# Reordered schedule of the shared PSUM bank's uses within a round

A Trainium2 kernel in raw Bass, reviewed for correctness before it was run.

## The reference

~~~python
import numpy as np
import jax
import jax.numpy as jnp
def _softmax(x, axis=-1):
    return jax.nn.softmax(x, axis=axis)
def _gelu(x):
    return jax.nn.gelu(x, approximate=True)
def _silu(x):
    return jax.nn.silu(x)
def _sigmoid(x):
    return jax.nn.sigmoid(x)
def _layernorm(x, axis=-1, eps=1e-05):
    m = jnp.mean(x, axis=axis, keepdims=True)
    v = jnp.var(x, axis=axis, keepdims=True)
    return (x - m) / jnp.sqrt(v + eps)
def _scatter_add(tgt, idx, src, axis=0):
    return tgt.at[idx].add(src)
def _segment_sum(src, seg, n):
    return jax.ops.segment_sum(src, seg, n)
kernel_name = 'mk_adj_ffn_d1_adj_r2_5cd2df'
def setup_inputs(seed: int=0):
    np.random.seed(seed)
    _w = jnp.asarray
    def _rec_inputs():
        import jax
        import jax.numpy as jnp
        _gk = jax.random.key(seed)
        x = -0.0005207 + 1.001 * jax.random.normal(jax.random.fold_in(_gk, 1), (8, 1024, 128), jnp.float32)
        _a = jax.random.bernoulli(jax.random.fold_in(_gk, 2), 0.015625, (1024, 1024))
        _a = jnp.logical_or(_a, jnp.swapaxes(_a, -1, -2))
        _a = jnp.logical_or(_a, jnp.eye(1024, dtype=bool))
        adj = _a.astype(jnp.int32)
        return (x, adj)
    x, adj = _rec_inputs()
    def _L0_gnn_setup():
        import jax, jax.numpy as jnp
        import numpy as np
        import math
        CHUNK = 128
        NUM_HEADS = 4
        EPS = 1e-05
        key = jax.random.key(seed)
        ks = jax.random.split(key, 12)
        B, N, F = (4, 1024, 128)
        x = jax.random.normal(ks[0], (B, N, F), dtype=jnp.float32)
        adj_matrix = jax.random.randint(ks[1], (N, N), 0, 2, dtype=jnp.int32)
        s = 1.0 / math.sqrt(F)
        Wq = jax.random.normal(ks[2], (F, F), dtype=jnp.float32) * s
        bq = jnp.zeros((F,), dtype=jnp.float32)
        Wk = jax.random.normal(ks[3], (F, F), dtype=jnp.float32) * s
        bk = jnp.zeros((F,), dtype=jnp.float32)
        Wv = jax.random.normal(ks[4], (F, F), dtype=jnp.float32) * s
        bv = jnp.zeros((F,), dtype=jnp.float32)
        Wo = jax.random.normal(ks[5], (F, F), dtype=jnp.float32) * s
        bo = jnp.zeros((F,), dtype=jnp.float32)
        gamma = jnp.ones((F,), dtype=jnp.float32)
        beta = jnp.zeros((F,), dtype=jnp.float32)
        return {'x': x, 'adj_matrix': adj_matrix, 'Wq': Wq, 'bq': bq, 'Wk': Wk, 'bk': bk, 'Wv': Wv, 'bv': bv, 'Wo': Wo, 'bo': bo, 'gamma': gamma, 'beta': beta}
    _L0_gnn_all = _L0_gnn_setup()
    _L0_gnn_in = {k: v for k, v in _L0_gnn_all.items() if k in ('Wq', 'bq', 'Wk', 'bk', 'Wv', 'bv', 'Wo', 'bo', 'gamma', 'beta')}
    del _L0_gnn_all
    def _L0_ffn_setup():
        import jax, jax.numpy as jnp
        import numpy as np
        B, S, D, E, H, K = (4, 2048, 128, 8, 256, 2)
        key = jax.random.key(seed)
        ks = jax.random.split(key, 6)
        x = jax.random.normal(ks[0], (B, S, D), jnp.float32)
        Wg = jax.random.normal(ks[1], (D, E), jnp.float32) * 0.02
        bg = jnp.zeros((E,), jnp.float32)
        W1 = jax.random.normal(ks[2], (E, D, H), jnp.float32) * 0.02
        b1 = jnp.zeros((E, H), jnp.float32)
        W2 = jax.random.normal(ks[3], (E, H, D), jnp.float32) * 0.02
        b2 = jnp.zeros((E, D), jnp.float32)
        return {'x': x, 'Wg': Wg, 'bg': bg, 'W1': W1, 'b1': b1, 'W2': W2, 'b2': b2}
    _L0_ffn_all = _L0_ffn_setup()
    _L0_ffn_in = {k: v for k, v in _L0_ffn_all.items() if k in ('Wg', 'bg', 'W1', 'b1', 'W2', 'b2')}
    del _L0_ffn_all
    return {'x': x, 'adj': adj, 'L0_gnn_Wq': _L0_gnn_in['Wq'], 'L0_gnn_bq': _L0_gnn_in['bq'], 'L0_gnn_Wk': _L0_gnn_in['Wk'], 'L0_gnn_bk': _L0_gnn_in['bk'], 'L0_gnn_Wv': _L0_gnn_in['Wv'], 'L0_gnn_bv': _L0_gnn_in['bv'], 'L0_gnn_Wo': _L0_gnn_in['Wo'], 'L0_gnn_bo': _L0_gnn_in['bo'], 'L0_gnn_gamma': _L0_gnn_in['gamma'], 'L0_gnn_beta': _L0_gnn_in['beta'], 'L0_ffn_Wg': _L0_ffn_in['Wg'], 'L0_ffn_bg': _L0_ffn_in['bg'], 'L0_ffn_W1': _L0_ffn_in['W1'], 'L0_ffn_b1': _L0_ffn_in['b1'], 'L0_ffn_W2': _L0_ffn_in['W2'], 'L0_ffn_b2': _L0_ffn_in['b2']}
def reference(x, adj, L0_gnn_Wq, L0_gnn_bq, L0_gnn_Wk, L0_gnn_bk, L0_gnn_Wv, L0_gnn_bv, L0_gnn_Wo, L0_gnn_bo, L0_gnn_gamma, L0_gnn_beta, L0_ffn_Wg, L0_ffn_bg, L0_ffn_W1, L0_ffn_b1, L0_ffn_W2, L0_ffn_b2):
    import jax
    import jax.numpy as jnp
    def _L0_gnn_ref(x, adj_matrix, Wq, bq, Wk, bk, Wv, bv, Wo, bo, gamma, beta):
        import jax, jax.numpy as jnp
        import numpy as np
        import math
        CHUNK = 128
        NUM_HEADS = 4
        EPS = 1e-05
        B, N, Fin = x.shape
        H = NUM_HEADS
        Dout = Wq.shape[0]
        Dh = Dout // H
        Nc = N // CHUNK
        q = (x @ Wq.T + bq).reshape(B, N, H, Dh).transpose(0, 2, 1, 3)
        k = (x @ Wk.T + bk).reshape(B, N, H, Dh).transpose(0, 2, 1, 3)
        v = (x @ Wv.T + bv).reshape(B, N, H, Dh).transpose(0, 2, 1, 3)
        kc = k.reshape(B, H, Nc, CHUNK, Dh)
        vc = v.reshape(B, H, Nc, CHUNK, Dh)
        scores = jnp.einsum('bhnd,bhjcd->bhnjc', q, kc) / jnp.sqrt(jnp.asarray(Dh, dtype=q.dtype))
        scores = jnp.clip(scores, -10.0, 10.0)
        mask = adj_matrix.reshape(N, Nc, CHUNK)[None, None]
        scores = jnp.where(mask == 0, jnp.asarray(-10.0, scores.dtype), scores)
        attn = jax.nn.softmax(scores, axis=-1)
        ctx = jnp.einsum('bhnjc,bhjcd->bhnd', attn, vc)
        ctx = ctx.transpose(0, 2, 1, 3).reshape(B, N, Dout)
        out = ctx @ Wo.T + bo
        out = out + x
        mu = jnp.mean(out, axis=-1, keepdims=True)
        var = jnp.mean(jnp.square(out - mu), axis=-1, keepdims=True)
        out = (out - mu) * jax.lax.rsqrt(var + EPS) * gamma + beta
        return out
    def _L0_ffn_ref(x, Wg, bg, W1, b1, W2, b2):
        import jax, jax.numpy as jnp
        import numpy as np
        B, S, D, E, H, K = (4, 2048, 128, 8, 256, 2)
        Bv, Sv, Dv = x.shape
        gate_scores = x @ Wg + bg
        _, idx = jax.lax.top_k(gate_scores, K)
        mask = jax.nn.one_hot(idx, E, dtype=x.dtype).sum(axis=-2)
        xf = x.reshape(-1, Dv)
        mf = mask.reshape(-1, E)
        h = jax.nn.gelu(jnp.einsum('td,edh->teh', xf, W1) + b1[None], approximate=False)
        y = jnp.einsum('teh,ehd->ted', h, W2) + b2[None]
        out = jnp.einsum('ted,te->td', y, mf)
        return out.reshape(Bv, Sv, Dv)
    x = x + _L0_gnn_ref(_layernorm(x, axis=-1), adj, L0_gnn_Wq, L0_gnn_bq, L0_gnn_Wk, L0_gnn_bk, L0_gnn_Wv, L0_gnn_bv, L0_gnn_Wo, L0_gnn_bo, L0_gnn_gamma, L0_gnn_beta)
    x = x + _L0_ffn_ref(_layernorm(x, axis=-1), L0_ffn_Wg, L0_ffn_bg, L0_ffn_W1, L0_ffn_b1, L0_ffn_W2, L0_ffn_b2)
    return x
_drawn_inputs = setup_inputs
def setup_inputs(seed=0):
    import zlib
    import numpy as np
    out = dict(_drawn_inputs(seed))
    spreads = {'L0_gnn_bq': (0.0, 0.1),
     'L0_gnn_bk': (0.0, 2.0),
     'L0_gnn_bv': (0.0, 0.1),
     'L0_gnn_bo': (0.0, 0.279),
     'L0_gnn_gamma': (1.0, 0.2),
     'L0_gnn_beta': (0.0, 0.1),
     'L0_ffn_bg': (0.0, 0.1),
     'L0_ffn_b1': (0.0, 0.574),
     'L0_ffn_b2': (0.0, 0.1)}
    factors = {}
    for name, (base, spread) in spreads.items():
        noise = np.random.default_rng([zlib.crc32(name.encode()), seed]).standard_normal(out[name].shape)
        drawn = base * np.exp(spread * noise) if base else spread * noise
        out[name] = jnp.asarray(drawn.astype(out[name].dtype))
    for name, factor in factors.items():
        out[name] = (out[name] * factor).astype(out[name].dtype)
    return out
~~~

## The kernel before

This version deadlocked:

~~~text
DeadlockException: Deadlock detected!
simulate(): machine quiescent with 7 timeline(s) still parked — deadlock:
  core 0 I-1098: parked on SemWait { wait: SyncWait { sync_type: semaphore, id: 175, ant_name: Some("hidden_ready"), wait_mode: sem_ge_imm, wait_value: Some(8), wait_reg: None }, receive_overhead_ns: 12 }
  core 0 I-236: parked on SemWait { wait: SyncWait { sync_type: semaphore, id: 158, ant_name: Some("xnbo_ready"), wait_mode: sem_ge_imm, wait_value: Some(6), wait_reg: None }, receive_overhead_ns: 0 }
  core 0 I-4966: parked on SemWait { wait: SyncWait { sync_type: semaphore, id: 111, ant_name: Some("score_ready"), wait_mode: sem_ge_imm, wait_value: Some(77), wait_reg: None }, receive_overhead_ns: 4 }
  core 0 I-7508: parked on SemWait { wait: SyncWait { sync_type: semaphore, id: 122, ant_name: Some("shared_filled"), wait_mode: sem_ge_imm, wait_value: Some(23), wait_reg: None }, receive_overhead_ns: 7 }
  core 0 I-7510: parked on DeviceAcquire { device: Engine { engine: DVE, component: WAIT_STAGE }, role: OTHER, parts: DeviceParts { mask: 65535, mode: 0 } }
  core 0 I-9184: parked on SemWait { wait: SyncWait { sync_type: semaphore, id: 117, ant_name: Some("z_inverted"), wait_mode: sem_ge_imm, wait_value: Some(9), wait_reg: None }, receive_overhead_ns: 35 }
  core 0 I-9186: parked on DeviceAcquire { device: Engine { engine: Pool, component: WAIT_STAGE }, role: OTHER, parts: DeviceParts { mask: 65535, mode: 0 } }
  Core 0: PE waits for ACT, ACT waits for PE.
[cut]
~~~

Parts that the change does not touch are left out, as marked.

~~~python
from contextlib import ExitStack
import numpy as np
import concourse.bass as bass
from concourse import mybir
F32 = mybir.dt.float32
F32R = mybir.dt.float32r
BF16 = mybir.dt.bfloat16
I32 = mybir.dt.int32
U32 = mybir.dt.uint32
ALU = mybir.AluOpType
ACT = mybir.ActivationFunctionType
P = 128
BATCH, SEQ, D = 8, 1024, 128
HEADS, DH = 4, 32
EXPERTS, HIDDEN = 8, 256
BLOCK = 512
TILES = BLOCK // P
BLOCKS = BATCH * SEQ // BLOCK
CHUNKS = SEQ // P
STEPS = CHUNKS * HEADS // 2
SQUARES = BLOCK // DH
SLICES = EXPERTS * HIDDEN // P
BURST = SLICES // 2
HALF = TILES
E_RING = 4
LN_EPS = 1e-5
SCORE_SCALE = 1.0 / float(np.sqrt(DH))
P_LOW = float(np.exp(np.float32(-10.0)))
P_HIGH = float(np.exp(np.float32(10.0)))
CONTEXT_LAG, TURN_LAG = 3, 4
PART_RING = 4
BURST_BANK = (0, 1, 2, 0, 1, 2, 1, 2)
BURST_BEFORE = (None, None, None, 0, 1, 2, 4, 5)
Y_BANK = (0, 1, 0, 2) * 2
FIRST, LAST = -3, BLOCKS + 2
LOOP_FROM, LOOP_TO = 5, 12
SHARED = [(0, "xnT", 2), (1, "x2T", -2), (2, "k", 2), (3, "gate", -2), (4, "v", 2), (5, "b2", -2),
          (6, "q", 2), (7, "proj", -1)]
AT = {name: at for at, name, _ in SHARED}
OFFSET = {name: d for _, name, d in SHARED}
class Round:
    def __init__(self, i, c):
        self.i, self.c = i, c
        self.loop = not isinstance(i, int)
        self.u = None if self.loop else 2 * i + c
    def lin(self, per, add):
        return 2 * per * self.i + (per * self.c + add)
    def par(self, d=0):
        return (self.c + d) % 2
    def twos(self, d, per, add=0):
        return per * self.i + (per * ((self.c + d) // 2 + 1) + add)
    def has(self, d):
        return self.loop or 0 <= self.u + d < BLOCKS
    def has_pair(self, s, d=0):
        return self.loop or 0 <= STEPS * self.u + s + d < STEPS * BLOCKS
    def chunk(self, s, lag):
        if (s - lag) % 2 or not self.has_pair(s, -lag):
            return None
        return (0 if s >= lag else -1), (s - lag) % STEPS // 2
    def next(self):
        return Round(self.i, self.c + 1)
    def previous(self):
        return Round(self.i, self.c - 1)
    def scored_early(self, s):
        return (s == BURST and self.has(-2)) or (s == 0 and self.has(-3))
    def upto(self, step, back=0):
        def count(u):
            return sum(1 for r in range(FIRST, u + 1) for at, _, d in SHARED
                       if 0 <= r + d < BLOCKS and (r < u or at <= step))
        if not self.loop:
            return count(self.u - back)
        per = len(SHARED)
        return self.lin(per, count(LOOP_FROM) - per * LOOP_FROM - per * back)
    def shared(self, name, back=0):
        return self.upto(AT[name], back)
SPLIT_AT = ((-2, 6), (-2, 7), (-1, 5), (-1, 7))
def ln_steps(u):
    if u.loop or u.u > 1:
        return 8, 8, 8, 8
    if u.u >= 0:
        return 8, 9, 11, 13
    return 3, 3, 3, 3
def third_now(u, s):
    if not u.loop and u.u <= 2:
        return (u.u, s) == (1, 14)
    return s == 0 and u.has(-2)
def need(eng, sem, value):
    if isinstance(value, int) and value <= 0:
        return
    eng.wait_ge(sem, value)
def rounds(eng, body):
    for u in range(FIRST, LOOP_FROM):
        body(Round(u // 2, u % 2))
    with eng.Fori((LOOP_FROM - 1) // 2, LOOP_TO // 2) as i:
        body(Round(i, 1))
        body(Round(i, 2))
    for u in range(LOOP_TO + 1, LAST + 1):
        body(Round(u // 2, u % 2))
def graph_transformer_layer(nc, x, adjT, wqT, bq, wkT, bk, wvT, bv, woT, bo, gamma, beta,
                            wg, bg, w1, b1T, w2, b2, out):
    ctx = ExitStack()
    with ctx:
        def sb(name, shape, dt=F32):
            return ctx.enter_context(nc.sbuf_tensor(name, shape, dt))
        def sem(name):
            return ctx.enter_context(nc.semaphore(name))
        def sem2(name):
            return [sem(f"{name}_{k}") for k in range(2)]
        def by_block(ap):
            return ap.rearrange("(v t p) d -> v p t d", t=TILES, p=P)
        x_blocks = by_block(x.rearrange("b n d -> (b n) d"))
        out_blocks = by_block(out.rearrange("b n d -> (b n) d"))
        scratch = nc.dram_tensor("xn_plus_bo_scratch", (BLOCKS, P, TILES, D), F32).ap()
        q_scratch = nc.dram_tensor("q_scratch", (2, P, BLOCK), F32).ap()
        k_scratch = nc.dram_tensor("k_scratch", (2, P, BLOCK), F32).ap()
        ident = sb("ident", [P, P])
        top = sb("top", [P, CHUNKS, SEQ])
        top_i = top[:].bitcast(I32)
        w_hi = sb("w_hi", [P, 4, D], F32R)
        w_lo = sb("w_lo", [P, 4, D], F32R)
        wg_hi_lo = sb("wg_hi_lo", [P, 2, EXPERTS], F32R)
        w1_hi = sb("w1_hi", [P, SLICES * P], F32R)
        w1_lo = sb("w1_lo", [P, SLICES * P], F32R)
        w2_sb = sb("w2_sb", [P, SLICES, D])
        b2_parts = [sb(f"b2_part{k}", [P, TILES * D], BF16) for k in range(3)]
        b1_sb = sb("b1_sb", [P, SLICES])
        bq_sb = sb("bq_sb", [P, 1])
        bk_sb = sb("bk_sb", [P, 1])
        rows = sb("rows", [P, 4, D])
        bv_row, bo_row, gamma_row, beta_row = (rows[:, k:k + 1, :].to_broadcast([P, TILES, D]) for k in range(4))
        bg_row = sb("bg_row", [P, 1, EXPERTS])
        expert_no = sb("expert_no", [P, 1, EXPERTS])
        minus_half = sb("minus_half", [P, TILES])
        k_stack = sb("k_stack", [P, HEADS, SEQ], F32R)
        q_stack = [sb(f"q_stack{k}", [P, HEADS, BLOCK], F32R) for k in range(2)]
        v_sb = sb("v_sb", [P, CHUNKS, D])
        one_column = sb("one_column", [P, 2, DH])
        probs = sb("probs", [P, E_RING, 2, BLOCK])
        ctx_part = sb("ctx_part", [P, PART_RING, SQUARES, DH])
        z_part = sb("z_part", [P, SQUARES, DH])
        z_inv = sb("z_inv", [P, 2, SQUARES, 1])
        ctx_sum = sb("ctx_sum", [P, 2, SQUARES, DH])
        x_in = sb("x_in", [P, TILES, D])
        xn = sb("xn", [P, TILES, D])
        xnbo = sb("xnbo", [P, TILES, D])
        xnT_hi = sb("xnT_hi", [P, BLOCK], F32R)
        xnT_lo = sb("xnT_lo", [P, BLOCK], F32R)
        q_hi = sb("q_hi", [P, BLOCK], F32R)
        q_lo = sb("q_lo", [P, BLOCK], F32R)
        k_hi = [sb(f"k_hi{k}", [P, BLOCK], F32R) for k in range(2)]
        k_lo = [sb(f"k_lo{k}", [P, BLOCK], F32R) for k in range(2)]
        v_new = [sb(f"v_new{k}", [P, HALF, D]) for k in range(2)]
        ctxT = sb("ctxT", [P, BLOCK])
        ctxT_hi = sb("ctxT_hi", [P, BLOCK], F32R)
        ctxT_lo = sb("ctxT_lo", [P, BLOCK], F32R)
        x_post = sb("x_post", [P, TILES, D])
        xnbo_post = sb("xnbo_post", [P, TILES, D])
        res = sb("res", [P, TILES, D])
        x2 = sb("x2", [P, TILES, D])
        xn2 = sb("xn2", [P, TILES, D])
        xn2T_hi = sb("xn2T_hi", [P, BLOCK], F32R)
        xn2T_lo = sb("xn2T_lo", [P, BLOCK], F32R)
        gates = sb("gates", [P, TILES, EXPERTS])
        best = sb("best", [P, TILES, 8])
        best_at = sb("best_at", [P, TILES, 8], U32)
        is_second = sb("is_second", [P, TILES, EXPERTS])
        gate_lo = sb("gate_lo", [P, TILES, EXPERTS])
        chosen = sb("chosen", [P, 2, TILES, EXPERTS])
        chosen_turn = sb("chosen_turn", [P, TILES * EXPERTS])
        chosenT = sb("chosenT", [P, TILES * EXPERTS], BF16)
        hidden = sb("hidden", [P, BURST, BLOCK])
        y_part = sb("y_part", [P, 2, TILES, D])
        y_sum = sb("y_sum", [P, 2, TILES, D])
        primed = sb("primed", [P, 1])
        def bank(name):
            return ctx.enter_context(nc.psum_tensor(name, [P, BLOCK], F32))
        scores_ps = [bank(f"scores_ps{k}") for k in range(2)]
        ctx_ps = bank("ctx_ps")
        z_ps = bank("z_ps")
        y_ps = bank("y_ps")
        shared_ps = bank("shared_ps")
        hidden_ps = [bank("hidden_ps0"), bank("hidden_ps1"), shared_ps]
        expert_ps = [hidden_ps[0], hidden_ps[1], y_ps]
        proj_loaded = sem("proj_loaded")
        rows_loaded = sem("rows_loaded")
        experts_loaded = sem("experts_loaded")
        adj_loaded = sem("adj_loaded")
        zeroed = sem("zeroed")
        passed = sem("passed")
        pool_consts = sem("pool_consts")
        split_hi = sem("split_hi")
        weights_split = sem("weights_split")
        top_raw = sem("top_raw")
        top_ready = sem("top_ready")
        score_ready = sem("score_ready")
        exp_done = sem("exp_done")
        probs_ready = sem("probs_ready")
        ctx_ready = sem("ctx_ready")
        ctx_turned = sem("ctx_turned")
        z_turned = sem("z_turned")
        z_inverted = sem("z_inverted")
        ctx_scaled = sem("ctx_scaled")
        ctx_added = sem("ctx_added")
        ctxT_ready = sem("ctxT_ready")
        ctxT_split = sem("ctxT_split")
        shared_filled = sem("shared_filled")
        shared_drained = sem("shared_drained")
        hi_ready = {n: sem(f"hi_ready_{n}") for n in ("xnT", "q", "k", "ctxT", "x2T")}
        x_loaded = sem("x_loaded")
        post_loaded = sem2("post_loaded")
        xnbo_stored = sem2("xnbo_stored")
        q_saved = sem("q_saved")
        k_saved = sem("k_saved")
        q_copied = sem("q_copied")
        k_copied = sem2("k_copied")
        v_copied = sem2("v_copied")
        y_stored = sem2("y_stored")
        ln = {}
        for n in ("first", "second", "third"):
            ln[n] = dict(stats=sb(f"ln_stats_{n}", [P, TILES, 6]), mv=sb(f"ln_mv_{n}", [P, TILES, 2]),
                         rstd=sb(f"ln_rstd_{n}", [P, TILES]), s_stats=sem(f"ln_stats_ready_{n}"),
                         s_mv=sem(f"ln_mv_ready_{n}"), s_eps=sem(f"ln_eps_added_{n}"),
                         s_rstd=sem(f"ln_rstd_ready_{n}"), s_out=sem(f"ln_out_ready_{n}"))
        xnbo_ready = sem("xnbo_ready")
        x_beta_ready = sem("x_beta_ready")
        res_ready = sem("res_ready")
        res_scaled = sem("res_scaled")
        x2_ready = sem("x2_ready")
        gate_lo_ready = sem("gate_lo_ready")
        best_ready = sem("best_ready")
        best_at_ready = sem("best_at_ready")
        ranks_ready = sem("ranks_ready")
        chosen_ready = sem("chosen_ready")
        turn_ready = sem("turn_ready")
        chosen_turned = sem("chosen_turned")
        b2_zeroed = sem("b2_zeroed")
        b2_loaded = sem("b2_loaded")
        b2_split = sem("b2_split")
# ... lines 239 to 251 left out
        W_Q, W_K, W_V, W_O = range(4)
        KEYS = HALF * P
        block = ctx.enter_context(nc.Block())
        @block.sync
        def _(sp):
# ... lines 257 to 304 left out
            def load_b2():
                sp.wait_ge(b2_zeroed, 1)
                for g in range(P // DH):
                    for t in range(TILES):
                        at = DH * g + EXPERTS * t
                        sp.dma_start(b2_stage[at:at + EXPERTS, t * D:(t + 1) * D], b2).then_inc(b2_loaded, 16)
            def body(u):
                copy = u.has(1) and (u.loop or u.u >= 1)
# ... lines 313 to 346 left out
        def _(pe):
            def fill(name, u, emit):
                (need_apart if name == "b2" else need)(pe, shared_drained, u.shared(name) + (-1))
                if name in ("xnT", "x2T") and u.has(-3):
                    need(pe, hidden_ready, u.lin(SLICES, -2 * SLICES))
                if name == "b2":
                    need_apart(pe, hidden_ready, u.lin(SLICES, BURST - 2 * SLICES))
                emit().then_inc(shared_filled, 1)
# ... lines 355 to 362 left out
            def shared_use(name, u):
                if name == "xnT":
                    need(pe, ln["first"]["s_out"], u.lin(1, 3))
                    fill(name, u, lambda: transposes(xn))
# ... lines 367 to 371 left out
                elif name == "v":
# ... lines 373 to 378 left out
                    fill(name, u, emit)
                elif name == "proj":
                    need(pe, ctxT_split, u.lin(1, 0))
                    def emit():
# ... lines 383 to 387 left out
                    fill(name, u, emit)
                elif name == "x2T":
                    need(pe, ln["third"]["s_out"], u.lin(1, -1))
                    fill(name, u, lambda: transposes(xn2))
                elif name == "gate":
                    def emit():
                        for t in range(TILES):
# ... lines 395 to 400 left out
                    fill(name, u, emit)
                elif name == "b2":
                    need_apart(pe, chosen_turned, u.lin(1, -1))
                    need(pe, b2_split, 3)
# ... lines 405 to 475 left out
            def body(u):
                for s in range(STEPS):
# ... lines 478 to 487 left out
                    if before_burst(u, s):
                        of, at = (u, BURST) if s < BURST else (u.next(), 0)
                        if of.has_pair(at):
                            both_scores(of, at)
                    for at, name, d in SHARED:
                        if at == s and u.has(d):
                            shared_use(name, u)
# ... lines 495 to 499 left out
        def _(act):
# ... lines 501 to 538 left out
            def body(u):
                for s in range(STEPS):
# ... lines 541 to 553 left out
                    if s == 5 and u.has(-1):
                        if u.has(-2):
                            need(act, shared_filled, u.shared("proj", back=1))
                        need(act, ctxT_ready, u.lin(1, 0))
                        nc.scalar.activation(ctxT_hi[:], ctxT[:], ACT.Copy).then_inc(hi_ready["ctxT"], 1)
                    for at, name, d in SHARED:
                        if at != s or not u.has(d):
                            continue
                        b = u.par(d)
                        if name == "xnT":
                            hi_part(u, name, xnT_hi[:], [(shared_filled, u.shared("q", back=1) if u.has(1) else 0)])
                        elif name == "q":
                            hi_part(u, name, q_hi[:], [(q_copied, u.lin(64, 64 * d))], bq_sb[:, 0:1])
                        elif name == "k":
                            hi_part(u, name, k_hi[b][:], [(k_copied[b], u.twos(d - 2, 64))], bk_sb[:, 0:1])
                        elif name == "x2T":
                            hi_part(u, name, xn2T_hi[:], [(hidden_pre, u.lin(SLICES, -2 * SLICES))])
                    if s in (BURST - 1, STEPS - 1) and u.has(-2):
# ... lines 572 to 574 left out
        def _(dve):
# ... lines 576 to 637 left out
            def drain(u, name):
                ps3 = shared_ps[:].rearrange("p (t d) -> p t d", t=TILES)
                if name == "xnT":
                    lo_part(u, name, xnT_lo[:], xnT_hi[:])
                elif name == "q":
# ... lines 643 to 646 left out
                elif name == "v":
# ... lines 648 to 650 left out
                    dve.tensor_tensor(v_new[b][:], ps3, bv_row, ALU.add).then_inc(shared_drained, 1)
                elif name == "proj":
                    filled(u, name)
                    need(dve, post_loaded[u.par(-1)], u.twos(-1, 32))
                    need(dve, x2_ready, u.lin(1, -1))
                    dve.tensor_tensor(res[:], ps3, xnbo_post[:], ALU.add).then_inc(shared_drained, 1)
                elif name == "x2T":
                    lo_part(u, name, xn2T_lo[:], xn2T_hi[:])
                elif name == "gate":
                    filled(u, name)
                    n = u.lin(1, -1)
# ... lines 662 to 683 left out
                    if u.has(-3):
                        need(dve, shared_filled, u.shared("b2", back=1))
                    dve.transpose(chosen_turn[:], c.rearrange("p t e -> p (t e)")).then_inc(turn_ready, 1)
                    dve.wait_ge(turn_ready, n)
                    dve.tensor_copy(chosenT[:], chosen_turn[:]).then_inc(chosen_turned, 1)
                elif name == "b2":
                    filled(u, name)
                    need(dve, y_stored[u.par(-2)], u.twos(-4, 16))
# ... lines 692 to 696 left out
            def body(u):
                for s in range(STEPS):
# ... lines 699 to 714 left out
                    if u.has_pair(s, -1):
                        probabilities(u, s)
                    for at, name, d in SHARED:
                        if at == s - 1 and u.has(d):
                            drain(u, name)
# ... lines 720 to 735 left out
                    if third_now(u, s):
                        n = u.lin(1, -1 if s == 0 else 0)
                        need(dve, x2_ready, n)
                        statistics(ln["third"], x2, n)
                        need(dve, shared_filled, u.shared("x2T", back=1) if u.has(-3) else 0)
                        normalise(ln["third"], xn2, x2, n)
                    at = ln_steps(u)
                    if s == at[0] and u.has(-1):
                        dve.wait_ge(shared_drained, u.shared("proj"))
                        statistics(ln["second"], res, u.lin(1, 0))
                    if s == at[1] and u.has(3):
# ... lines 747 to 750 left out
                    if s == at[3] and u.has(3):
                        need(dve, shared_filled, u.shared("xnT") if u.has(2) else 0)
                        need(dve, xnbo_ready, u.lin(1, 3))
                        normalise(ln["first"], xn, x_in, u.lin(1, 4))
            rounds(dve, body)
        @block.gpsimd
        def _(pool):
# ... lines 758 to 792 left out
            def add_expert(u, e, back):
                need(pool, y_masked, u.lin(EXPERTS, e + 1 - back * EXPERTS))
                need(pool, y_added, u.lin(EXPERTS, e - back * EXPERTS))
                if e == 0:
                    need(pool, shared_drained, u.shared("b2"))
                dst = y_sum[:, u.par(-back), :, :]
                nc.gpsimd.tensor_tensor(dst, dst, y_part[:, e % 2, :, :], ALU.add).then_inc(y_added, 1)
            def body(u):
                for s in range(STEPS):
# ... lines 802 to 823 left out
                    if s == 12 and u.has(-1):
                        need(pool, res_scaled, u.lin(1, 0))
                        need(pool, x_beta_ready, u.lin(1, 0))
                        if u.has(-2):
                            need(pool, shared_drained, u.shared("b2"))
                        nc.gpsimd.tensor_tensor(x2[:], res[:], x_post[:], ALU.add).then_inc(x2_ready, 1)
                    if s == 13 and u.has(3):
# ... lines 831 to 834 left out
def kernel(x, adj, L0_gnn_Wq, L0_gnn_bq, L0_gnn_Wk, L0_gnn_bk, L0_gnn_Wv, L0_gnn_bv, L0_gnn_Wo, L0_gnn_bo,
# ... lines 836 to 838 left out
    laid = dict(x=x, adjT=np.asarray(adj).T, wqT=np.asarray(L0_gnn_Wq).T, bq=L0_gnn_bq,
                wkT=np.asarray(L0_gnn_Wk).T, bk=L0_gnn_bk, wvT=np.asarray(L0_gnn_Wv).T, bv=L0_gnn_bv,
                woT=np.asarray(L0_gnn_Wo).T, bo=L0_gnn_bo, gamma=L0_gnn_gamma, beta=L0_gnn_beta,
                wg=L0_ffn_Wg, bg=L0_ffn_bg, w1=L0_ffn_W1,
                b1T=np.asarray(L0_ffn_b1).reshape(SLICES, P).T, w2=L0_ffn_W2, b2=L0_ffn_b2)
    nc = bacc.Bacc("TRN2", target_bir_lowering=False, num_devices=1)
    arrays, args = {}, []
    for name, value in laid.items():
        a = np.ascontiguousarray(value)
        arrays[f"in_{name}"] = a
        args.append(nc.dram_tensor(f"in_{name}", a.shape, mybir.dt.from_np(a.dtype), kind="ExternalInput").ap())
    out = nc.dram_tensor("out", (BATCH, SEQ, D), F32, kind="ExternalOutput").ap()
# ... lines 851 to 854 left out
~~~

## The change

One PSUM bank, `shared_ps`, serves eight short matmul groups per round and is also the third bank of the two hidden-layer bursts. The table `SHARED` fixes at which step each group is issued, and every `shared_filled` and `shared_drained` count is derived from it. The change moves the `b2` product to step 9, after the first burst and ahead of the expert sums that start from it. It also puts the gate directly after `x2T`, with `k`, `v`, `q` and `proj` on steps 4 to 7.

~~~diff
--- before.py
+++ after.py
@@ -33,10 +33,10 @@
 BURST_BEFORE = (None, None, None, 0, 1, 2, 4, 5)
 Y_BANK = (0, 1, 0, 2) * 2
 FIRST, LAST = -3, BLOCKS + 2
 LOOP_FROM, LOOP_TO = 5, 12
-SHARED = [(0, "xnT", 2), (1, "x2T", -2), (2, "k", 2), (3, "gate", -2), (4, "v", 2), (5, "b2", -2),
-          (6, "q", 2), (7, "proj", -1)]
+SHARED = [(0, "xnT", 2), (1, "x2T", -2), (3, "gate", -2), (4, "k", 2), (5, "v", 2),
+          (6, "q", 2), (7, "proj", -1), (9, "b2", -2)]
 AT = {name: at for at, name, _ in SHARED}
 OFFSET = {name: d for _, name, d in SHARED}
 class Round:
     def __init__(self, i, c):
~~~

## The check

The check is the build for the chip, then a run in the instruction-level simulator with its race detector on. The run must end, and the outputs must be finite and agree with the reference within bounds. The ways it can end:

A. it passes
B. a data race: two accesses to the same memory (SBUF, PSUM or DRAM) that nothing orders, a PSUM bank conflict among them
C. a semaphore race: a wait that different increments can meet, or an increment or clear that is not ordered with a wait and can change what the wait sees
D. deadlock or hang: instructions wait on each other for ever, whether the build finds the cycle, the simulator stops, or the run times out
E. NaN or inf turns up in an output or on the way
F. wrong values: finite, but they differ from the reference by more than the check allows
G. a read of memory that was never written or still holds another tile's data, or an access out of bounds
H. the build refuses the kernel: no space, an operand or instruction that the hardware rules do not allow, or a check of the builder such as low-precision accumulation
I. the chip stops the program with an error

## The review, before the run

**The old deadlock.** In round u, `fill` for `b2` waits `need_apart(pe, hidden_ready, u.lin(SLICES, BURST - 2 * SLICES))`, which is 16(u-2)+8. ACT handles the first burst of block u-2 under `if s in (BURST - 1, STEPS - 1)`, so that count is reached only after PE has issued the burst at step 7. With `b2` at step 5 and u=2, PE waits for `hidden_ready` 8 before issuing the burst that produces it. The report agrees. DVE waits for `shared_filled` 23, and the old table gives 17 through round 1 plus xnT, x2T, k, gate, v and b2. At step 9 the burst is already issued, so the wait can be met.

**Can b2 at step 9 deadlock?** PE at step 9 needs `proj` drained, `chosen_turned` u-1, `b2_split` 3 and eight hidden slices.
- `proj` is drained by DVE at s=8. That needs the exponentials of pair 7, which should precede ACT's burst.
- `chosen_turned` comes from DVE at s=4.
- The scores of step 8 are issued before the burst by `both_scores`, so ACT and DVE have work while PE waits.
- DVE drains `b2` at s=10. Pool needs it for expert 0 and at step 12 for `x2`.
- `y_part` has two buffers. ACT stalls only if it masks expert 2 before s=10. The schedule is not shown.

**Counts.** The table is still sorted by step with one entry per step, so `upto` matches PE's fill order and DVE's drain order. Each fill waits for `u.shared(name) + (-1)`, meaning every earlier use is drained. In the loop (u=5..12) all eight entries exist, and also in rounds 4 and 13, so `count(LOOP_FROM) - 8*LOOP_FROM - 8*back` is exact. In rounds 14 to 17 missing entries are counted out. `shared_filled` rises only on PE and the visible increments of `shared_drained` are DVE's, so no foreign increment is seen to meet a wait.

**shared_ps against the bursts.** Slices 2, 5 and 7 of a burst use this bank.
- After the second burst the first user is xnT, or x2T from round 14. Both wait for `u.lin(SLICES, -2 * SLICES)`, all slices of block u-3.
- After the first burst the first user is now `b2`, which waits for half of block u-2. The existing waits fit the new order.
- In the other direction, the first burst must wait for `proj` drained and the second for `b2` drained. That code is not shown. A count through `upto(s)` adjusts itself, while a fixed `"proj"` would not by itself cover the b2 drain. This place deserves the least trust.

**Other buffers**
- `xnT_hi`: rewritten after `u.shared("q", back=1)`. q still follows k and v, so all three readers are covered.
- `xn2T_hi`: rewritten after `hidden_pre` 16(u-2), which follows the gate of that round in PE order.
- `chosenT`: rewritten at s=4 after `u.shared("b2", back=1)`, so b2's later read is covered.
- `x2`: Pool overwrites it at step 12 after `u.shared("b2")`. b2 drains at s=10, so block u-2 is still in place if that drain adds x2.
- `y_sum`: the b2 drain waits for the store of block u-4. Expert 0 waits for the b2 drain.
- `res`: the second layer norm waits for `u.shared("proj")`, drained earlier in the same DVE step.
- `k_hi`, `q_hi`, `v_new`: the visible ACT waits count blocks, not steps. k is two steps later but still precedes v and q. q stays at step 6, which the old run passed in rounds up to 1.

**Adjacent steps.** k at 4 behind gate at 3 has the same shape as the old v behind gate. v at 5 behind k at 4 has the same shape as the old gate behind k. PE at step s waits for DVE's drain at s, which depends on step s-1.

**Build, reads, numerics.** No operand, shape or buffer size changes, and the old version reached simulation. The arithmetic does not change.

The rounds after the first burst have never run in the preceding version, so some risk remains there.

Chances: A 0.80, B 0.06, C 0.01, D 0.07, E 0.005, F 0.03, G 0.01, H 0.01, I 0.005.

Forecast: A

## The result

The version passed the check.

## Why

**The cycle the move removes.** The earlier version deadlocked and this one passed, with only the `SHARED` table changed.

In the old code order of round 2, step 5 comes first: `b2` reaches `need_apart(pe, hidden_ready, u.lin(SLICES, BURST - 2 * SLICES))`, which is 16·2 + 8 − 32 = 8. The holder stands later. ACT serves a hidden burst under `if s in (BURST - 1, STEPS - 1) and u.has(-2)`, so first at step 7 of round 2. PE therefore waited for a count that needed later PE work, while ACT needed PE's next scores.

The report fits: `hidden_ready` 8, `score_ready` 77, and DVE on `shared_filled` 23. The old table gives 4 + 4 + 4 + 5 = 17 uses through round 1, and `b2` is the sixth in round 2. The new table puts `b2` at step 9, after the burst that serves its wait.

**Why the wait must stay.** `hidden_ps` ends in `shared_ps`, and `BURST_BANK` puts slices 2, 5 and 7 of each burst there. `b2` is now the first shared use after the first burst, and its count asks for all eight slices of that half. Without the wait, `b2` could overwrite a slice ACT has still to read (not run).

After the second burst the first use is `xnT`, or `x2T` once `xnT` has ended. Both carry `u.lin(SLICES, -2 * SLICES)`, all slices through block u−3.

**The counts follow the table.** `fill` waits for `u.shared(name) + (-1)`, and `upto` counts every entry with `at <= step`. In round 2 the order is now xnT 18, x2T 19, gate 20, k 21, v 22, q 23, proj 24, b2 25. In the loop the step-9 count is 8u + 9. It gives 49 at u = 5, equal to the direct count, and the static round 13 gives 113, which continues it.

The rule behind this is one entry per step. Had `b2` shared step 7 with `proj`, listed after it, `upto(7)` in round 2 would be 25 for both. `proj` would then wait for 24 drains when only 23 uses precede it, a wait on itself (not run).

**Readers after the move.**
- `xnT_hi` is rewritten after `u.shared("q", back=1)`. Since q is still the last of k, v and q, that one count covers all three. Putting k or v behind q would leave its read uncovered by this wait (not run).
- `chosenT` is rewritten only after `u.shared("b2", back=1)`, a derived count that moves with `b2`.
- Pool starts expert 0, and overwrites `x2` at step 12, only after `need(pool, shared_drained, u.shared("b2"))`. DVE drains `b2` at s = 10, and the completed run shows that neither wait holds PE up for good.
- `b2` needs `chosen_turned`, which comes from the gate's drain. The gate stays at step 3, so that chain gained slack.

**What is not settled.** The waits PE takes before each burst are left out above, so the order between `b2`'s drain and the second burst cannot be quoted. The race detector accepted it. How much slack remains before `y_part` holds up ACT, and whether `b2` at step 8 or 10 would also pass, is not run.

## On a chip

The PSUM page of the Trainium skill says two engines touching one bank and quadrant at once raise an error and spoil data. The visible code orders `shared_ps` with `hidden_ready` and `shared_drained`, but no chip run is shown, and the waits before the bursts are left out. How closely ScalarE's tables and the float32r matmuls match the simulator's numbers is also open; nothing shown settles that.

## The review in hindsight

The forecast was right. The deciding step was to work out `hidden_ready` 8 for round 2, find its holder behind `b2` in the old order, and conclude: "At step 9 the burst is already issued, so the wait can be met." Checking 23 against the old table tied the report to `b2` rather than to some other use.

One comparison was loose: "k at 4 behind gate at 3 has the same shape as the old v behind gate." ACT has a branch for k, `hi_part(u, name, k_hi[b][:], ...)`, and none for v. With k at 4, ACT itself can wait at step 4 for a fill that waits for DVE's drain of the gate. That chain through ACT was not in the old v case. The nearer model was the old k behind x2T, which the old run had got past in round 2, since DVE stood at count 23. The conclusion held, but that argument did not carry it.

The place it trusted least, the second burst against `b2`'s drain, was in lines left out above. Leaving it open was fair.

## What to carry to other kernels

When a step moves in a hand-written schedule, take each wait in front of it, compute its value for the first round in which it is active, and find the increment in every engine's code order. If that increment needs a later instruction of the waiting engine, the kernel stops, as the earlier version did. Where counts are derived from a table, check the table's own rules too: one use per step, and the last reader of a buffer still last.
